# A change to a kernel

A Trainium2 kernel in raw Bass. Each change is traced through the code before it is run; then its result is given, and at the end why.

## The kernel

This version passes the check below. Parts that the changes do not touch are left out, as marked.

~~~python
# ... lines 1 to 4 stand in the diff
BF16 = mybir.dt.bfloat16
F32R = mybir.dt.float32r
ALU = mybir.AluOpType
ACT = mybir.ActivationFunctionType
AX_X = mybir.AxisListType.X
P = 128
BANK = 512
EPS = 1e-5
HEADS = 16
class Chain:
    def __init__(self, engine, sem, done=0):
        self.engine, self.sem, self.done = engine, sem, done
    def __call__(self, instruction):
        self.done = self.done + 1
        instruction.then_inc(self.sem, 1)
        self.engine.wait_ge(self.sem, self.done)
def attention_and_butterfly_ffn(nc, x, w_qkv, b_qk_columns, b_v, w_exp, b_exp, up_planes, up_bias_columns, down_planes,
                                w_con_t, b_con, down_bias, out):
    B, N, D = x.shape
    HD = D // HEADS
    KD = D // P
    TILES = B * N // P
    CT = BANK // P
    CHUNKS = TILES // CT
    HID = w_exp.shape[1]
    HT = HID // P
    STAGES = up_planes.shape[0]
    PAIRS = HID // 2
    QB = 2048
    SUPER = B * N * HEADS // QB
    QG = QB // BANK
    QT = QB // P
    KT = N // P
# ... lines 38 to 56 stand in the diff
    out_tiles = out.rearrange("b (t p) d -> p (b t) d", p=P)
    with ExitStack() as ctx:
        before_ffn = ctx.enter_context(ExitStack())
        def sb(name, shape, dt=F32, until=ctx):
            return until.enter_context(nc.sbuf_tensor(name, shape, dt))
        def sem(name):
            return ctx.enter_context(nc.semaphore(name))
        psum = ctx.enter_context(nc.psum_tensor("psum", [P, 8, BANK], F32))
# ... lines 65 to 70 left out
        w_down_t = sb("w_down_t", [P, KD, HID])
        planes = sb("planes", [P, 2, 4, PAIRS], until=before_ffn)
# ... lines 73 to 78 stand in the diff
        wqkv = sb("wqkv", [P, KD, 3 * D], until=prepare)
        bqk = sb("bqk", [P, 2 * KD], until=prepare)
        bv = sb("bv", [P, D], until=prepare)
        btail = sb("btail", [P, 2, D], until=prepare)
        stats = sb("stats", [P, 2 * CT, 6], until=prepare)
        mv = sb("mv", [P, 2 * CT, 2], until=prepare)
        std = sb("std", [P, 2, CT], until=prepare)
        rstd = sb("rstd", [P, 2, CT], until=prepare)
        eps = sb("eps", [P, 1], until=prepare)
        wait_slot = sb("wait_slot", [P, 1], until=prepare)
        xn = sb("xn", [P, 2 * CT, D], until=prepare)
# ... lines 90 to 98 stand in the diff
                for first, part, copies in ((0, 0, 2), (2, 1, 1)):
                    src = q_dram[part:part + 1, rows, QB * half:QB * half + QB].to_broadcast([copies, HD, QB])
                    dst = q_rows[slot][lower + HD * first:lower + HD * (first + copies), :].bitcast(F32)
                    sp.dma_start(dst, src).then_inc(s_q[slot], 16)
        def load_k(sp, head, slot):
            rows = bass.ds(HD * head, HD)
            for half in range(2):
                for first, count in ((0, 2), (2, 1)):
# ... lines 107 to 112 stand in the diff
        s_x = [sem(f"x_loaded{n}") for n in range(2)]
        s_moments = sem("moments_done")
# ... lines 115 to 118 left out
        s_xt_ps = sem("xt_transposed")
        s_xt = sem("xt_copied")
# ... lines 121 to 126 stand in the diff
        s_v_out = [sem(f"v_stored{n}") for n in range(2)]
        s_xt_out = [sem(f"xt_stored{n}") for n in range(2)]
        def from_chunk(m):
# ... lines 130 to 143 stand in the diff
                nc.gpsimd.memset(ident[:, :], 0.0).then_inc(s_ident, 1)
# ... lines 145 to 153 left out
                nc.gpsimd.tensor_tensor(btail[:, 0, :], btail[:, 0, :], btail[:, 1, :], ALU.add).then_inc(s_res, 1)
# ... lines 155 to 161 left out
            def _(sp):
# ... lines 163 to 172 left out
                def step(c, i, p, before, left):
# ... lines 174 to 179 stand in the diff
                        sp.wait_ge(s_moments, 2 * CT * (c + 3))
                        sp.dma_start(y[:, bass.ds(CT * c + 4 * CT, CT), :],
                                     x_tiles[:, bass.ds(CT * c + 4 * CT, CT), :]).then_inc(s_x[p], 16)
                    b, of_row = c // (CHUNKS // B), c % (CHUNKS // B)
                    sp.wait_ge(s_xt, KD * c + KD)
                    sp.dma_start(xnt_dram[:, :, bass.ds(BANK * c, BANK)], xnt[:, KD * p:KD * p + KD, :]).then_inc(s_xt_out[p], 16)
                    for m in range(2 * KD):
                        sp.wait_ge(s_parts, 2 * KD * c + m + 1)
                        rows = bass.ds(D * b + P * (m % KD), P)
# ... lines 189 to 198 stand in the diff
                    act.wait_ge(s_moments, 2 * CT * c + 2 * CT)
# ... lines 200 to 205 left out
                for k in range(KD):
                    nc.scalar.copy(xnt[:, k, :], ps_xt[:, k, :]).then_inc(s_xt, 1)
                act.wait_ge(s_w, 16 * 5)
                def step(c, i, p, before, left):
                    def copy_next(q):
# ... lines 211 to 214 left out
                        for k in range(KD):
                            nc.scalar.copy(xnt[:, KD * q + k, :], ps_xt[:, k, :]).then_inc(s_xt, 1)
                    for m in range(2 * KD):
                        if m == KD and left > 1:
                            copy_next(1 - p)
                        act.wait_ge(s_qk_ps, 2 * KD * c + m + 1)
                        if before:
                            act.wait_ge(s_parts_out[m], 16 * c)
                        nc.scalar.activation(in_chunk_order(m, parts[:, PARTS * m, :]), from_chunk(m),
# ... lines 224 to 230 stand in the diff
                    return y[:, bass.ds(CT * c + t, 1), :].rearrange("p o d -> p (o d)")
# ... lines 232 to 255 left out
                def low_part(c, m):
                    dve.wait_ge(s_high, 2 * KD * c + m + 1)
                    high = in_chunk_order(m, parts[:, PARTS * m, :].bitcast(F32))
                    nc.vector.scalar_tensor_tensor(in_chunk_order(m, parts[:, PARTS * m + 1, :]), from_chunk(m),
                                                   bqk[:, m:m + 1], high, ALU.add, ALU.subtract).then_inc(s_parts, 1)
                def step(c, i, p, before, left):
                    if left > 2:
                        moments(c + 2, i + 1, p)
                    for m in range(KD):
# ... lines 265 to 272 stand in the diff
                        dve.wait_ge(s_v_ps, 2 * c + t + 1)
                        dst = v_sb[:, HEADS * p:HEADS * p + HEADS, 2 * HD * t:2 * HD * t + 2 * HD]
# ... lines 275 to 281 stand in the diff
                    pe.wait_ge(s_xn, CT * c + CT)
                    if not first:
                        pe.wait_ge(s_xt, KD * c)
                    for k in range(KD):
                        for t in range(CT):
                            last = nc.tensor.transpose(ps_xt[:, k, P * t:P * t + P],
                                                       xn[:, CT * p + t, P * k:P * k + P], ident[:, :])
                    last.then_inc(s_xt_ps, 1)
# ... lines 290 to 292 left out
                def step(c, i, p, before, left):
# ... lines 294 to 296 left out
                    for m in range(2 * KD):
                        if m == KD and left > 1:
                            transposes(c + 1, 1 - p)
                        for k in range(KD):
                            last = nc.tensor.matmul(ps_qk[:, m, :], wqkv[:, k, P * m:P * m + P],
                                                    xnt[:, KD * p + k, :], start=(k == 0), stop=(k == KD - 1))
                        last.then_inc(s_qk_ps, 1)
                    if before:
                        pe.wait_ge(s_v, 2 * c)
                    for t in range(CT):
                        for k in range(KD):
                            last = nc.tensor.matmul(ps_v[:, t // 2, (t % 2) * D:(t % 2) * D + D],
                                                    xnt[:, KD * p + k, P * t:P * t + P],
# ... lines 310 to 361 stand in the diff
            for p in range(2):
                engine.wait_ge(s_v_out[p], 16 * CHUNKS // 2)
                engine.wait_ge(s_xt_out[p], 16 * CHUNKS // 2)
        with nc.Block() as block:
            @block.gpsimd
            def _(pool):
                wait_for_stores(pool)
                nc.gpsimd.memset(probs[0:MAX_PARTS, 0, :], 1.0).then_inc(s_ones, 1)
                ones = Chain(pool, s_set)
                ones(nc.gpsimd.memset(v_cols[:, :, HD:HD + 1], 1.0))
                ones(nc.gpsimd.memset(v_cols[:, :, HD + 1:VW], 0.0))
                chain = Chain(pool, s_fold)
                chain(nc.gpsimd.memset(w_up[:, 2, :], 0.0))
# ... lines 375 to 419 stand in the diff
                sp.wait_ge(s_ones, 1)
                for slot in range(2):
# ... lines 422 to 472 stand in the diff
                    nc.vector.tensor_copy(neg_parts[:, 0:QT], neg_max[:, :]).then_inc(s_fin, 1)
                def low_part(m):
# ... lines 475 to 628 stand in the diff
        xn_low = sb("xn_low", [P, 2 * KD, BANK], F32R)
        gelus = sb("gelus", [P, 2, BANK])
        hidden_high = sb("hidden_high", [P, HT, BANK], F32R)
        hidden_low = sb("hidden_low", [P, HT, BANK], F32R)
# ... lines 633 to 671 left out
                def step(c, p, more=True):
                    if more:
                        sp.wait_ge(s_xp, c + 1)
                        load(c + 2, p)
                    sp.wait_ge(s_d, c + 1)
                    tiles = bass.ds(CT * c, CT)
                    sp.dma_start(out_tiles[:, tiles, :], y[:, tiles, :]).then_inc(s_out, 16)
# ... lines 679 to 727 left out
                def step(c, i, p, first):
                    up(c, i, p, first)
                    down(c, p, first)
# ... lines 731 to 737 left out
                def step(c, i, p, first):
                    for m in range(HT):
                        act.wait_ge(s_h_ps, HT * c + m + 1)
                        if not first or m >= 2:
                            act.wait_ge(s_h_low, HT * c + m - 1)
                        nc.scalar.activation(gelus[:, m % 2, :], ps_h[:, m % 4, :], ACT.Gelu,
                                             bias=bias_up[:, 1, m:m + 1]).then_inc(s_h, 1)
                        act.wait_ge(s_h, HT * c + m + 1)
                        nc.scalar.copy(hidden_high[:, m, :], gelus[:, m % 2, :]).then_inc(s_h_high, 1)
# ... lines 747 to 776 left out
                def step(c, i, p, left):
                    for m in range(HT):
                        dve.wait_ge(s_h_high, HT * c + m + 1)
                        nc.vector.tensor_tensor(hidden_low[:, m, :], gelus[:, m % 2, :], hidden_high[:, m, :].bitcast(F32),
                                                ALU.subtract).then_inc(s_h_low, 1)
                    if left > 1:
                        split_xn(c + 1, i + p, 1 - p)
                    dve.wait_ge(s_d_ps, c + 1)
                    tiles = y[:, bass.ds(CT * c, CT), :]
                    nc.vector.tensor_tensor(tiles, ps_d[:, :, 0:D], tiles, ALU.add).then_inc(s_d, 1)
# ... lines 787 to 791 left out
def kernel(L0_attn_x, L0_attn_W_qkv, L0_attn_b_qkv, L0_ffn_W_exp, L0_ffn_b_exp, L0_ffn_up_weights, L0_ffn_up_bias,
# ... lines 793 to 800 left out
    D = L0_attn_x.shape[-1]
# ... lines 802 to 812 left out
    for name, a in data.items():
        a = np.ascontiguousarray(a)
        arrays[f"in_{name}"] = a
        args.append(nc.dram_tensor(f"in_{name}", a.shape, mybir.dt.from_np(a.dtype), kind="ExternalInput").ap())
# ... lines 817 to 821 left out
~~~

## The check

Each version is built for the chip and then run in the instruction-level simulator with its race detector on. The run must end, and the outputs must be finite and agree with the reference within bounds. A version can fail by a data race, a semaphore race, a deadlock, NaN or inf, wrong values, a read of memory that it has not written, or a refusal by the build. The simulator fills memory that was never written with NaN and refuses most reads of bytes that still belong to an earlier tile.

## Change 1, to the kernel above

~~~diff
--- before.py
+++ after.py
@@ -1,4 +1,5 @@
 from contextlib import ExitStack
+from itertools import accumulate
 import concourse.bass as bass
 from concourse import mybir
 F32 = mybir.dt.float32
@@ -38,19 +39,22 @@
     PARTS = 2
     ROWS = 3 * HD
     VW = 32
-    REGIONS = QT * N // (2 * BANK)
     MAX_PARTS = 2
     HALF_N = N // 2
     HALF_P = P // 2
     UNITS = KT // 2
     EXPS = QG * KT
-    ITEMS = REGIONS + 1
-    TURN_POS = 4
-    AHEAD = 14
-    BEHIND = 4
-    LEAD = 6
+    PIECES = N // BANK
+    TILES_ALL = SUPER * QT
+    UNITS_ALL = SUPER * UNITS
+    TURN_TILE = 2
+    AHEAD = QT + 5
+    COLUMNS = PIECES - 1
+    WEIGHT_OPS = 36
+    LOWEST = -3.4e38
     q_dram = nc.dram_tensor("q_parts", [PARTS, B * D, N], F32, kind="Internal").ap()
     k_dram = nc.dram_tensor("k_parts", [PARTS, B * D, N], F32, kind="Internal").ap()
+    diff_dram = nc.dram_tensor("k_difference_parts", [PARTS, B * D, BANK], F32, kind="Internal").ap()
     v_dram = nc.dram_tensor("v_columns", [B * HEADS, P, KT, HD], F32, kind="Internal").ap()
     xnt_dram = nc.dram_tensor("xn_transposed", [P, KD, B * N], F32, kind="Internal").ap()
     x_tiles = x.rearrange("b (t p) d -> p (b t) d", p=P)
@@ -73,6 +77,7 @@
         fold = sb("fold", [P, 3, PAIRS], until=before_ffn)
         q_rows = [sb("q_rows0", [P, QB], F32R, until=before_ffn)]
         k_rows = [sb("k_rows0", [P, HALF_N], F32R, until=before_ffn)]
+        k_diff = [sb("k_diff0", [P, BANK], F32R, until=before_ffn)]
         prepare = ctx.enter_context(ExitStack())
         def row(vector, n=P):
             return vector.rearrange("(a d) -> a d", a=1).to_broadcast([n, vector.shape[0]])
@@ -90,9 +95,11 @@
         xnt = sb("xnt", [P, 2 * KD, BANK], until=prepare)
         v_sb = sb("v_sb", [P, 2 * HEADS, CT * HD], until=prepare)
         parts = sb("parts", [P, 2 * KD * PARTS, BANK], F32R, until=prepare)
+        k_kept = sb("k_kept", [P, KD, BANK], until=prepare)
+        diff_parts = sb("diff_parts", [P, KD * PARTS, BANK], F32R, until=prepare)
         s_q = [sem(f"q_rows_loaded{n}") for n in range(4)]
         s_k = [sem(f"k_rows_loaded{n}") for n in range(2)]
-        LOADS = 4
+        LOADS, K_LOADS = 4, 6
         def load_q(sp, head, half, slot):
             rows = bass.ds(HD * head, HD)
             for lower in (0, HALF_P):
@@ -107,6 +114,10 @@
                     src = k_dram[0:count, rows, HALF_N * half:HALF_N * half + HALF_N]
                     lower = HALF_P * half + HD * first
                     sp.dma_start(k_rows[slot][lower:lower + HD * count, :].bitcast(F32), src).then_inc(s_k[slot], 16)
+            for first, count in ((0, 2), (2, 1)):
+                lower = HALF_P + HD * first
+                sp.dma_start(k_diff[slot][lower:lower + HD * count, :].bitcast(F32), diff_dram[0:count, rows, :])\
+                  .then_inc(s_k[slot], 16)
         ps_xt, ps_qk, ps_v = psum[:, 0:2, :], psum[:, 2:6, :], psum[:, 6:8, :]
         s_w = sem("weights_loaded")
         s_ident = sem("ident_made")
@@ -121,6 +132,11 @@
         s_qk_ps = sem("qk_multiplied")
         s_high = sem("high_part_done")
         s_parts = sem("parts_done")
+        s_kept = sem("k_kept")
+        s_diff = sem("k_difference_done")
+        s_diff_high = sem("k_difference_high_part")
+        s_diff_low = sem("k_difference_split")
+        s_diff_out = sem("k_difference_stored")
         s_v_ps = sem("v_multiplied")
         s_v = sem("v_done")
         s_parts_out = [sem(f"parts_stored{n}") for n in range(2 * KD)]
@@ -130,14 +146,11 @@
             return ps_qk[:, m, :].rearrange("p (k t) -> p k t", t=QT) if m < KD else ps_qk[:, m, :]
         def in_chunk_order(m, dst):
             return dst.rearrange("p (t k) -> p k t", t=QT) if m < KD else dst
-        def chunk_loop(engine, step):
-            for p in range(2):
-                step(p, 0, p, p, CHUNKS - p)
-            with engine.Fori(1, CHUNKS // 2 - 2) as i:
-                for p in range(2):
-                    step(2 * i + p, i, p, 2, CHUNKS)
-            for c in range(CHUNKS - 4, CHUNKS):
-                step(c, c // 2, c % 2, 2, CHUNKS - c)
+        def chunk_loop(step):
+            for c in range(CHUNKS):
+                step(c, c // 2, c % 2, min(c, 2), CHUNKS - c)
+        IN_ROW = CHUNKS // B
+        DIFF_FROM, DIFF_TO = IN_ROW - 2, IN_ROW - 1
         with nc.Block() as block:
             @block.gpsimd
             def _(pool):
@@ -174,6 +187,7 @@
                     if left == 4:
                         for m in range(2 * KD):
                             sp.wait_ge(s_parts_out[m], 16 * (CHUNKS // B))
+                        sp.wait_ge(s_diff_out, 16 * KD)
                         load_k(sp, 0, 0)
                         load_q(sp, 0, 0, 0)
                     if left > 4:
@@ -189,10 +203,16 @@
                         dst = (q_dram if m < KD else k_dram)[:, rows, bass.ds(BANK * of_row, BANK)]
                         sp.dma_start(dst.rearrange("n r k -> r n k"), parts[:, PARTS * m:PARTS * m + PARTS, :].bitcast(F32))\
                           .then_inc(s_parts_out[m], 16)
+                    if of_row == DIFF_TO:
+                        for k in range(KD):
+                            sp.wait_ge(s_diff_low, KD * b + k + 1)
+                            rows = bass.ds(D * b + P * k, P)
+                            sp.dma_start(diff_dram[:, rows, :].rearrange("n r k -> r n k"),
+                                         diff_parts[:, PARTS * k:PARTS * k + PARTS, :].bitcast(F32)).then_inc(s_diff_out, 16)
                     sp.wait_ge(s_v, 2 * c + 2)
                     dst = v_dram[bass.ds(HEADS * b, HEADS), :, bass.ds(CT * of_row, CT), :].rearrange("h p t d -> p h (t d)")
                     sp.dma_start(dst, v_sb[:, HEADS * p:HEADS * p + HEADS, :]).then_inc(s_v_out[p], 16)
-                chunk_loop(sp, step)
+                chunk_loop(step)
             @block.scalar
             def _(act):
                 def deviation(c, p):
@@ -224,7 +244,14 @@
                                              ACT.Identity, bias=bqk[:, m:m + 1]).then_inc(s_high, 1)
                     if left > 2:
                         deviation(c + 2, p)
-                chunk_loop(act, step)
+                    b, of_row = c // IN_ROW, c % IN_ROW
+                    if of_row == DIFF_TO:
+                        for k in range(KD):
+                            act.wait_ge(s_diff, KD * b + k + 1)
+                            if b > 0:
+                                act.wait_ge(s_diff_out, 16 * KD * b)
+                            nc.scalar.copy(diff_parts[:, PARTS * k, :], k_kept[:, k, :]).then_inc(s_diff_high, 1)
+                chunk_loop(step)
             @block.vector
             def _(dve):
                 def x_tile(c, t):
@@ -265,8 +292,22 @@
                         low_part(c, m)
                     if left > 2:
                         normalise(c + 2, p)
+                    b, of_row = c // IN_ROW, c % IN_ROW
                     for m in range(KD, 2 * KD):
+                        k = m - KD
+                        if of_row == DIFF_FROM:
+                            dve.wait_ge(s_high, 2 * KD * c + m + 1)
+                            nc.vector.tensor_copy(k_kept[:, k, :], ps_qk[:, m, :]).then_inc(s_kept, 1)
+                        if of_row == DIFF_TO:
+                            dve.wait_ge(s_high, 2 * KD * c + m + 1)
+                            dve.wait_ge(s_kept, KD * b + k + 1)
+                            nc.vector.tensor_tensor(k_kept[:, k, :], k_kept[:, k, :], ps_qk[:, m, :], ALU.subtract).then_inc(s_diff, 1)
                         low_part(c, m)
+                    if of_row == DIFF_TO:
+                        for k in range(KD):
+                            dve.wait_ge(s_diff_high, KD * b + k + 1)
+                            nc.vector.tensor_tensor(diff_parts[:, PARTS * k + 1, :], k_kept[:, k, :],
+                                                    diff_parts[:, PARTS * k, :].bitcast(F32), ALU.subtract).then_inc(s_diff_low, 1)
                     if before > 1:
                         dve.wait_ge(s_v_out[p], 16 * i)
                     for t in range(2):
@@ -275,7 +316,7 @@
                         nc.vector.tensor_tensor(dst.rearrange("p h (t d) -> p t h d", d=HD),
                                                 ps_v[:, t, :].rearrange("p (t h d) -> p t h d", t=2, d=HD), bv_pair, ALU.add)\
                           .then_inc(s_v, 1)
-                chunk_loop(dve, step)
+                chunk_loop(step)
             @block.tensor
             def _(pe):
                 def transposes(c, p, first=False):
@@ -310,52 +351,65 @@
                                                     wqkv[:, k, 2 * D:3 * D], start=(k == 0), stop=(k == KD - 1))
                         if t % 2:
                             last.then_inc(s_v_ps, 1)
-                chunk_loop(pe, step)
+                chunk_loop(step)
         prepare.close()
         probs = sb("probs", [P, 4, QG * BANK], until=before_ffn)
         v_cols = sb("v_cols", [P, 2 * KT, VW], until=before_ffn)
         q_rows += [sb(f"q_rows{n}", [P, QB], F32R, until=before_ffn) for n in range(1, 4)]
         k_rows += [sb("k_rows1", [P, HALF_N], F32R, until=before_ffn)]
+        k_diff += [sb("k_diff1", [P, BANK], F32R, until=before_ffn)]
         o_t = sb("o_t", [P, QT, VW], until=before_ffn)
-        maxima = sb("maxima", [P, 2, REGIONS], until=before_ffn)
+        maxima = sb("maxima", [P, 2, QT * COLUMNS], until=before_ffn)
         neg_max = sb("neg_max", [P, QT], until=before_ffn)
         neg_parts = sb("neg_parts", [P, MAX_PARTS * QT], BF16, until=before_ffn)
         neg_rows = sb("neg_rows", [MAX_PARTS * QT, P], F32R, until=before_ffn)
         recip = sb("recip", [P, QT], until=before_ffn)
-        ps_max = [psum[:, 0:2, :], psum[:, 2:4, :]]
-        ps_s = psum[:, 4:7, :]
+        spill = sb("spill", [P, 2, BANK], until=before_ffn)
+        merged = sb("merged", [P, BANK], BF16, until=before_ffn)
+        ps_s = psum[:, 0:4, :]
+        ps_max = psum[:, 4:7, :]
         ps_o = psum[:, 7, :]
-        def score_bank(c, e):
-            return (EXPS * c + e) % 3
-        def taken_back(c, e):
-            return 2 if c == 0 and e < 2 else 3
-        def item(m, pos):
-            return ITEMS * m + pos - 1
-        def slot_of(m, pos):
-            return (m + pos + 1) % 2
-        def region_at(pos):
-            return pos if pos < TURN_POS else pos - 1
+        PIECE = [(1, 0), (1, 1), (0, 0), (1, 2), (0, 1), (0, 2), (1, 3), (0, 3)]
+        DIFFERENCE, MERGED = 3, 6
+        SCORE = [(r // 2 % 2, 2 * (r // 4) + r % 2) for r in range(2 * QG)]
+        LAST_OF_HALF = [max(r for r in range(2 * QG) if SCORE[r][0] == h) for h in range(2)]
+        use_of, by_vector, by_scalar = {}, [], []
+        def use(what, vector):
+            use_of[what] = len(by_vector)
+            by_vector.append(int(vector))
+            by_scalar.append(int(not vector))
+        use((0, DIFFERENCE), False)
+        for n in range(TILES_ALL + TURN_TILE + 1):
+            if n % QT == TURN_TILE and n > QT:
+                use(("neg", n // QT - 1), True)
+            for j in range(PIECES if n < TILES_ALL else 0):
+                if j != DIFFERENCE:
+                    use((n, j), True)
+                elif n + 1 < TILES_ALL:
+                    use((n + 1, j), False)
+        vector_uses, scalar_uses = list(accumulate(by_vector)), list(accumulate(by_scalar))
+        def region(n):
+            return ps_max[:, n % 3, :]
         s_ones = sem("k_ones_made")
         s_ones_in = sem("k_ones_in_place")
         s_vc = [sem(f"v_cols_loaded{n}") for n in range(2)]
         s_set = sem("constants_set")
         s_region = sem("region_multiplied")
-        s_region_free = sem("region_slot_free")
+        s_region_free = sem("region_reduced")
+        s_diff_ps = sem("difference_multiplied")
+        s_spilled = sem("difference_rectified")
         s_fin = sem("maxima_finished")
         s_neg_in = sem("neg_rows_in_place")
         s_score = sem("scores_multiplied")
         s_exp = sem("exps_done")
         s_pv = sem("probs_used")
         s_o_free = sem("sums_transposed")
-        s_evac = sem("sums_taken")
+        s_recip = sem("sums_inverted")
+        s_evac = sem("sums_added")
         s_plane = [sem(f"planes_loaded{n}") for n in range(2)]
         s_wld = sem("ffn_weights_loaded")
         s_fold = sem("pool_chain")
         FIN = 3
-        EVAC = 3
-        def superblocks(engine, step):
-            for s in range(SUPER):
-                step(s, s % 4, s // 4, s >= SUPER - 4)
         def wait_for_stores(engine):
             for m in range(2 * KD):
                 engine.wait_ge(s_parts_out[m], 16 * CHUNKS)
@@ -375,45 +429,66 @@
                 pool.dma_start(w_up[:, 0:KD, :], w_exp.rearrange("(k p) n -> p k n", p=P)).then_inc(s_wld, 16)
                 pool.dma_start(w_up[0:1, 2, :], row(b_exp, 1)).then_inc(s_wld, 16)
                 pool.dma_start(w_down_t[:, :, :], w_con_t.rearrange("(k p) n -> p k n", p=P)).then_inc(s_wld, 16)
-                pool.wait_ge(s_wld, 48)
                 turns = [(w_up, 3, up_planes, s) for s in range(STAGES)]
                 turns += [(w_down_t, KD, down_planes, s) for s in reversed(range(STAGES))]
+                rows_of_turns = [(n, r) for n, turn in enumerate(turns) for r in range(turn[1])]
+                mult, add = ALU.mult, ALU.add
                 def load_planes(n):
                     _, _, src, s = turns[n]
                     flat = src[s].rearrange("a b k -> (a b k)")
                     pool.dma_start(planes[:, n % 2, :, :].rearrange("p a k -> p (a k)"), row(flat)).then_inc(s_plane[n % 2], 16)
+                def fold_weights(k):
+                    n, r = rows_of_turns[k // 6]
+                    w, _, _, s = turns[n]
+                    stride, down = 2 ** s, w is w_down_t
+                    pair = w[:, :, :].rearrange("p r (n two s) -> p r n two s", two=2, s=stride)
+                    a, b = pair[:, r, :, 0, :], pair[:, r, :, 1, :]
+                    def plane(to, of):
+                        index = 2 * of + to if down else 2 * to + of
+                        return planes[:, n % 2, index, :].rearrange("p (n s) -> p n s", s=stride)
+                    def tmp(q):
+                        return fold[:, q, :].rearrange("p (n s) -> p n s", s=stride)
+                    if k % 6 == 0:
+                        if r == 0:
+                            if n + 1 < len(turns):
+                                load_planes(n + 1)
+                            if n == 0:
+                                pool.wait_ge(s_wld, 48)
+                            pool.wait_ge(s_plane[n % 2], 16 * (n // 2 + 1))
+                        nc.gpsimd.tensor_tensor(tmp(0), a, plane(0, 0), mult).then_inc(s_fold, 1)
+                        chain.done += 1
+                    if k % 6 == 1:
+                        nc.gpsimd.tensor_tensor(tmp(1), b, plane(0, 1), mult).then_inc(s_fold, 1)
+                        chain.done += 1
+                    if k % 6 == 2:
+                        chain(nc.gpsimd.tensor_tensor(tmp(2), a, plane(1, 0), mult))
+                    if k % 6 == 3:
+                        chain(nc.gpsimd.tensor_tensor(a, tmp(0), tmp(1), add))
+                    if k % 6 == 4:
+                        chain(nc.gpsimd.tensor_tensor(tmp(0), b, plane(1, 1), mult))
+                    if k % 6 == 5:
+                        chain(nc.gpsimd.tensor_tensor(b, tmp(2), tmp(0), add))
+                def scale_and_add(s):
+                    pool.wait_ge(s_recip, s + 1)
+                    dims = o_t[:, :, 0:HD]
+                    chain(nc.gpsimd.tensor_tensor(dims, dims, recip[:, :].unsqueeze(2).to_broadcast([P, QT, HD]), ALU.mult))
+                    dst = y[:, s:s + 1, :].rearrange("p o (t d) -> p (o t) d", d=HD)
+                    nc.gpsimd.tensor_tensor(dst, dst, dims, ALU.add).then_inc(s_evac, 1)
                 load_planes(0)
-                for n, (w, rows, _, s) in enumerate(turns):
-                    if n + 1 < len(turns):
-                        load_planes(n + 1)
-                    pool.wait_ge(s_plane[n % 2], 16 * (n // 2 + 1))
-                    stride = 2 ** s
-                    pair = w[:, :, :].rearrange("p r (n two s) -> p r n two s", two=2, s=stride)
-                    down = w is w_down_t
-                    for r in range(rows):
-                        a, b = pair[:, r, :, 0, :], pair[:, r, :, 1, :]
-                        def plane(to, of):
-                            index = 2 * of + to if down else 2 * to + of
-                            return planes[:, n % 2, index, :].rearrange("p (n s) -> p n s", s=stride)
-                        def tmp(q):
-                            return fold[:, q, :].rearrange("p (n s) -> p n s", s=stride)
-                        mult, add = ALU.mult, ALU.add
-                        nc.gpsimd.tensor_tensor(tmp(0), a, plane(0, 0), mult).then_inc(s_fold, 1)
-                        nc.gpsimd.tensor_tensor(tmp(1), b, plane(0, 1), mult).then_inc(s_fold, 1)
-                        chain.done += 2
-                        chain(nc.gpsimd.tensor_tensor(tmp(2), a, plane(1, 0), mult))
-                        chain(nc.gpsimd.tensor_tensor(a, tmp(0), tmp(1), add))
-                        chain(nc.gpsimd.tensor_tensor(tmp(0), b, plane(1, 1), mult))
-                        chain(nc.gpsimd.tensor_tensor(b, tmp(2), tmp(0), add))
+                for s in range(SUPER):
+                    for k in range(WEIGHT_OPS * s, min(WEIGHT_OPS * s + WEIGHT_OPS, 6 * len(rows_of_turns))):
+                        fold_weights(k)
+                    scale_and_add(s)
+                pool.wait_ge(s_evac, SUPER)
             @block.sync
             def _(sp):
                 def load_v(n, slot):
                     src = v_dram[bass.ds(n, 1), :, :, :].rearrange("o p t d -> (o p) t d")
                     sp.dma_start(v_cols[:, KT * slot:KT * slot + KT, 0:HD], src).then_inc(s_vc[slot], 16)
-                def place_neg(n, slot, pos=TURN_POS):
-                    sp.wait_ge(s_region_free, item(n + 1, pos) + 3)
+                def place_neg(m):
+                    sp.wait_ge(s_region_free, vector_uses[use_of["neg", m]])
                     for lower in (0, HALF_P):
-                        dst = q_rows[slot][lower + ROWS:lower + ROWS + MAX_PARTS, :].bitcast(F32)
+                        dst = q_rows[m % 4][lower + ROWS:lower + ROWS + MAX_PARTS, :].bitcast(F32)
                         sp.dma_start(dst, neg_rows[:, :].bitcast(F32)).then_inc(s_neg_in, 16)
                 wait_for_stores(sp)
                 load_q(sp, 0, 1, 1)
@@ -422,51 +497,77 @@
                     for lower in (0, HALF_P):
                         dst = k_rows[slot][lower + ROWS:lower + ROWS + MAX_PARTS, :].bitcast(F32)
                         sp.dma_start(dst, probs[0:MAX_PARTS, 0, :]).then_inc(s_ones_in, 16)
+                sp.wait_ge(s_set, 2)
                 load_v(0, 0)
-                place_neg(0, 0)
-                def step(s, c, i, last):
-                    head = 2 * i + c // 2 + 1
-                    more = not (last and c >= 2)
-                    sp.wait_ge(s_exp, EXPS * s + 4)
+                place_neg(0)
+                for s in range(SUPER):
+                    head, more = s // 2 + 1, s + 2 < SUPER
+                    if s > 0:
+                        sp.wait_ge(s_exp, EXPS * s)
                     if more:
-                        load_q(sp, head, c % 2, (c + 2) % 4)
-                    if more and c % 2 == 0:
-                        load_k(sp, head, (c // 2 + 1) % 2)
-                        sp.wait_ge(s_pv, KT * s + 4)
-                        load_v(head, (c // 2 + 1) % 2)
-                    if not (last and c == 3):
-                        place_neg(s + 1, (c + 1) % 4, 0 if last and c == 2 else TURN_POS)
-                superblocks(sp, step)
+                        load_q(sp, head, s % 2, (s + 2) % 4)
+                    if more and s % 2 == 0:
+                        load_k(sp, head, head % 2)
+                        if s > 0:
+                            sp.wait_ge(s_pv, KT * s)
+                        load_v(head, head % 2)
+                    if s + 1 < SUPER:
+                        place_neg(s + 1)
                 sp.wait_ge(s_neg_in, 2 * 16 * SUPER)
+                sp.wait_ge(s_ones_in, 16 * 4)
                 for n in range(4):
                     sp.wait_ge(s_q[n], 16 * LOADS * SUPER // 4)
                 for n in range(2):
-                    sp.wait_ge(s_k[n], 16 * LOADS * SUPER // 4)
+                    sp.wait_ge(s_k[n], 16 * K_LOADS * SUPER // 4)
                     sp.wait_ge(s_vc[n], 16 * SUPER // 4)
             @block.scalar
             def _(act):
-                def step(s, c, i, last):
-                    for u in range(UNITS):
-                        for g in range(QG):
-                            for half in range(2):
-                                e = 2 * QG * u + 2 * g + half
-                                if g == 0:
-                                    act.wait_ge(s_pv, KT * s + 2 * u + half + 1)
-                                act.wait_ge(s_score, EXPS * s + e + 1)
-                                nc.scalar.activation(probs[:, (2 * u + half) % 4, BANK * g:BANK * g + BANK],
-                                                     ps_s[:, score_bank(c, e), :], ACT.Exp).then_inc(s_exp, 1)
-                superblocks(act, step)
+                def exp(u, r):
+                    half, g = SCORE[r]
+                    if g == 0 and u >= 2:
+                        act.wait_ge(s_pv, 2 * (u - 2) + half + 1)
+                    act.wait_ge(s_score, 2 * QG * u + r + 1)
+                    nc.scalar.activation(probs[:, 2 * (u % 2) + half, BANK * g:BANK * g + BANK],
+                                         ps_s[:, r % 4, :], ACT.Exp).then_inc(s_exp, 1)
+                def rectify(n):
+                    act.wait_ge(s_diff_ps, n + 1)
+                    if n >= 2:
+                        act.wait_ge(s_region_free, vector_uses[use_of[n - 2, MERGED]])
+                    nc.scalar.activation(spill[:, n % 2, :], region(use_of[n, DIFFERENCE]), ACT.Relu).then_inc(s_spilled, 1)
+                for n in range(AHEAD):
+                    rectify(n)
+                act.wait_ge(s_ones_in, 16 * 4)
+                for r in range(QG):
+                    exp(0, r)
+                rectify(AHEAD)
+                for r in range(QG, 2 * QG):
+                    exp(0, r)
+                for u in range(UNITS_ALL):
+                    if u + 1 < UNITS_ALL:
+                        for r in range(QG):
+                            exp(u + 1, r)
+                    if u + AHEAD + 1 < TILES_ALL:
+                        rectify(u + AHEAD + 1)
+                    if u + 1 < UNITS_ALL:
+                        for r in range(QG, 2 * QG):
+                            exp(u + 1, r)
             @block.vector
             def _(dve):
-                for n, (signal, count) in enumerate(((s_region_free, 2), (s_exp, 4), (s_pv, 4), (s_o_free, 1), (s_evac, 1))):
-                    nc.vector.memset(recip[:, n:n + 1], 0.0).then_inc(signal, count)
-                def reduce_region(n, number, slot, parity):
-                    dve.wait_ge(s_region, number + 1)
-                    nc.vector.tensor_reduce(maxima[:, parity, n:n + 1], ps_max[slot].rearrange("p a b -> p (a b)"),
-                                            axis=AX_X, op=ALU.max).then_inc(s_region_free, 1)
-                def negate(m, number, parity):
-                    dve.wait_ge(s_region_free, number + 3)
-                    nc.vector.tensor_reduce(neg_max[:, :], maxima[:, parity, :].rearrange("p (t r) -> p t r", t=QT),
+                def reduce_piece(n, j):
+                    use = use_of[n, j]
+                    column = COLUMNS * (n % QT) + j - (j > DIFFERENCE)
+                    largest = maxima[:, n // QT % 2, column:column + 1]
+                    if j == MERGED:
+                        dve.wait_ge(s_spilled, n + 1)
+                        dve.wait_ge(s_region, vector_uses[use])
+                        nc.vector.tensor_tensor_reduce(merged[:, :], region(use), spill[:, n % 2, :], 1.0, LOWEST,
+                                                       ALU.add, ALU.max, accum_out=largest).then_inc(s_region_free, 1)
+                    else:
+                        dve.wait_ge(s_region, vector_uses[use])
+                        nc.vector.tensor_reduce(largest, region(use), axis=AX_X, op=ALU.max).then_inc(s_region_free, 1)
+                def negate(m):
+                    dve.wait_ge(s_region_free, vector_uses[use_of[QT * m + QT - 1, PIECES - 1]])
+                    nc.vector.tensor_reduce(neg_max[:, :], maxima[:, m % 2, :].rearrange("p (t r) -> p t r", t=QT),
                                             axis=AX_X, op=ALU.max, negate=True).then_inc(s_fin, 1)
                 def high_part(m):
                     dve.wait_ge(s_fin, FIN * m + 1)
@@ -475,154 +576,130 @@
                     dve.wait_ge(s_fin, FIN * m + 2)
                     nc.vector.tensor_tensor(neg_parts[:, QT:2 * QT], neg_max[:, :], neg_parts[:, 0:QT],
                                             ALU.subtract).then_inc(s_fin, 1)
-                def copy_rows(m, number, slot, first=False):
-                    if not first:
+                def copy_rows(m):
+                    use = use_of["neg", m]
+                    if m > 0:
                         dve.wait_ge(s_neg_in, 2 * 16 * m)
-                    dve.wait_ge(s_region, number + 1)
-                    turned = ps_max[slot][0:MAX_PARTS * QT, 0, 0:P // 2].bitcast(BF16)
+                    dve.wait_ge(s_region, vector_uses[use])
+                    turned = region(use)[0:MAX_PARTS * QT, 0:P // 2].bitcast(BF16)
                     nc.vector.tensor_copy(neg_rows[:, :], turned).then_inc(s_region_free, 1)
-                def handle(m, even, pos, first=False):
-                    if pos == TURN_POS:
-                        copy_rows(m - 1, item(m, pos), slot_of(even, pos), first)
-                    else:
-                        reduce_region(region_at(pos), item(m, pos), slot_of(even, pos), even)
-                    if pos == 0:
-                        negate(m - 1, item(m, 0) - 1, 1 - even)
-                    if pos == 1:
-                        high_part(m - 1)
-                    if pos == 2:
-                        low_part(m - 1)
                 def turn(s):
-                    dve.wait_ge(s_pv, KT * s + KT + 4)
-                    dve.wait_ge(s_evac, EVAC * s + 1)
+                    dve.wait_ge(s_pv, KT * s + KT)
+                    if s > 0:
+                        dve.wait_ge(s_evac, s)
                     nc.vector.transpose(o_t[:, :, :].rearrange("p t v -> p (t v)"), ps_o).then_inc(s_o_free, 1)
                 def invert(s):
-                    dve.wait_ge(s_o_free, s + 2)
-                    nc.vector.reciprocal(recip[:, :], o_t[:, :, HD]).then_inc(s_evac, 1)
-                def scale(s):
-                    dve.wait_ge(s_evac, EVAC * s + 2)
-                    dims = o_t[:, :, 0:HD]
-                    nc.vector.tensor_tensor(dims, dims, recip[:, :].unsqueeze(2).to_broadcast([P, QT, HD]), ALU.mult)\
-                      .then_inc(s_evac, 1)
-                def add(s):
-                    dve.wait_ge(s_evac, EVAC * s + 3)
-                    dst = y[:, bass.ds(s, 1), :].rearrange("p o (t d) -> p (o t) d", d=HD)
-                    nc.vector.tensor_tensor(dst, dst, o_t[:, :, 0:HD], ALU.add).then_inc(s_evac, 1)
-                for n in range(REGIONS):
-                    reduce_region(n, n, n % 2, 0)
-                for pos in range(AHEAD + BEHIND):
-                    handle(1, 1, pos, first=True)
-                def step(s, c, i, last):
-                    for r in range(ITEMS):
-                        d, pos = divmod(AHEAD + BEHIND + r, ITEMS)
-                        to = c + 1 + d
-                        if not last or to < 4:
-                            handle(s + 1 + d, to % 2, pos)
-                        elif to == 4 and r == ITEMS - BEHIND - 2:
-                            m = SUPER - 1
-                            negate(m, item(SUPER, 0) - 1, 1)
-                            high_part(m)
-                            low_part(m)
-                            copy_rows(m, item(SUPER, 0), slot_of(0, 0))
-                        if r == ITEMS - BEHIND - 1:
-                            turn(s)
-                        if r == ITEMS - BEHIND:
-                            invert(s)
-                        if r == ITEMS - BEHIND + 1:
-                            scale(s)
-                        if r == ITEMS - BEHIND + 2:
-                            add(s)
-                superblocks(dve, step)
+                    dve.wait_ge(s_o_free, s + 1)
+                    nc.vector.reciprocal(recip[:, :], o_t[:, :, HD]).then_inc(s_recip, 1)
+                for n in range(TILES_ALL + AHEAD + 1):
+                    m, t = divmod(n, QT)
+                    s, u = divmod(n - AHEAD, QT)
+                    if m > 0 and t == TURN_TILE and m <= SUPER:
+                        copy_rows(m - 1)
+                    for j in range(PIECES):
+                        if n < TILES_ALL and j != DIFFERENCE:
+                            reduce_piece(n, j)
+                        if 0 < m <= SUPER and t == 1:
+                            if j == 1:
+                                negate(m - 1)
+                            if j == 2:
+                                high_part(m - 1)
+                            if j == 4:
+                                low_part(m - 1)
+                        if s > 0 and u == 0 and j == 1:
+                            invert(s - 1)
+                    if s >= 0 and u == QT - 1:
+                        turn(s)
             @block.tensor
             def _(pe):
-                def region_half(c, pos, slot, half):
-                    t, keys = region_at(pos) // 4, region_at(pos) % 4 * BANK
-                    lower = HALF_P * half
-                    return nc.tensor.matmul(ps_max[slot][:, half, :], q_rows[c][lower:lower + ROWS, P * t:P * t + P],
-                                            k_rows[c // 2][lower:lower + ROWS, keys:keys + BANK], start=True, stop=True)
-                def neg_to_rows(m, number, slot):
+                def free_region(use):
+                    if use >= 3 and by_vector[use - 3]:
+                        pe.wait_ge(s_region_free, vector_uses[use - 3])
+                    if use >= 3 and by_scalar[use - 3]:
+                        pe.wait_ge(s_spilled, scalar_uses[use - 3])
+                def piece(n, j):
+                    if j == DIFFERENCE:
+                        n += 1
+                    if n >= TILES_ALL:
+                        return
+                    m, t = divmod(n, QT)
+                    if t == 0 and j == DIFFERENCE:
+                        pe.wait_ge(s_q[m % 4], 16 * LOADS * (m // 4 + 1))
+                        pe.wait_ge(s_k[m // 2 % 2], 16 * K_LOADS * (m // 4 + 1))
+                    half, chunk = PIECE[j]
+                    lower, at = HALF_P * half, m // 2 % 2
+                    keys = k_diff[at] if j == DIFFERENCE else k_rows[at][:, BANK * chunk:BANK * chunk + BANK]
+                    free_region(use_of[n, j])
+                    nc.tensor.matmul(region(use_of[n, j]), q_rows[m % 4][lower:lower + ROWS, P * t:P * t + P],
+                                     keys[lower:lower + ROWS, :], start=True, stop=True)\
+                      .then_inc(s_diff_ps if j == DIFFERENCE else s_region, 1)
+                def neg_to_rows(m):
+                    use = use_of["neg", m]
                     pe.wait_ge(s_fin, FIN * (m + 1))
-                    pe.wait_ge(s_region_free, number + 1)
-                    turned = ps_max[slot][0:MAX_PARTS * QT, 0, 0:P // 2].bitcast(BF16)
+                    free_region(use)
+                    turned = region(use)[0:MAX_PARTS * QT, 0:P // 2].bitcast(BF16)
                     nc.tensor.transpose(turned, neg_parts[:, :], ident_bf[:, :]).then_inc(s_region, 1)
-                def score(s, c, e, first=False):
-                    u, g, half = e // (2 * QG), e // 2 % QG, e % 2
-                    if e == 0:
+                def score(u, r):
+                    if u >= UNITS_ALL:
+                        return
+                    s, e = u // UNITS, 2 * QG * u + r
+                    half, g = SCORE[r]
+                    if u % UNITS == 0 and r == 0:
                         pe.wait_ge(s_neg_in, 2 * 16 * (s + 1))
-                    if not first or e > 2:
-                        pe.wait_ge(s_exp, EXPS * s + e - taken_back(c, e) + 1 + 4)
-                    lower = HALF_P * half
-                    nc.tensor.matmul(ps_s[:, score_bank(c, e), :],
-                                     k_rows[c // 2][lower:lower + ROWS + MAX_PARTS, P * u:P * u + P],
-                                     q_rows[c][lower:lower + ROWS + MAX_PARTS, BANK * g:BANK * g + BANK],
+                    if e >= 4:
+                        pe.wait_ge(s_exp, e - 3)
+                    lower, key = HALF_P * half, P * (u % UNITS)
+                    nc.tensor.matmul(ps_s[:, r % 4, :], k_rows[s // 2 % 2][lower:lower + ROWS + MAX_PARTS, key:key + P],
+                                     q_rows[s % 4][lower:lower + ROWS + MAX_PARTS, BANK * g:BANK * g + BANK],
                                      start=True, stop=True).then_inc(s_score, 1)
-                def sums(s, c, u, half):
-                    if u == 0 and half == 0:
-                        pe.wait_ge(s_o_free, s + 1)
-                    pe.wait_ge(s_exp, EXPS * s + 2 * QG * u + 2 * QG - 1 + half + 4)
+                def sums(u, half):
+                    s, at = divmod(u, UNITS)
+                    head = s // 2
+                    if at == 0 and half == 0:
+                        if s > 0:
+                            pe.wait_ge(s_o_free, s)
+                        pe.wait_ge(s_vc[head % 2], 16 * (head // 2 + 1))
+                    pe.wait_ge(s_exp, 2 * QG * u + LAST_OF_HALF[half] + 1)
                     for g in range(QG):
-                        last = nc.tensor.matmul(ps_o[VW * g:VW * g + VW, :], v_cols[:, KT * (c // 2) + UNITS * half + u, :],
-                                                probs[:, (2 * u + half) % 4, BANK * g:BANK * g + BANK],
-                                                start=(u == 0 and half == 0), stop=(u == UNITS - 1 and half == 1))
+                        last = nc.tensor.matmul(ps_o[VW * g:VW * g + VW, :], v_cols[:, KT * (head % 2) + UNITS * half + at, :],
+                                                probs[:, 2 * (u % 2) + half, BANK * g:BANK * g + BANK],
+                                                start=(at == 0 and half == 0), stop=(at == UNITS - 1 and half == 1))
                     last.then_inc(s_pv, 1)
-                pe.wait_ge(s_k[0], 16 * LOADS)
-                pe.wait_ge(s_q[0], 16 * LOADS)
-                for n in range(REGIONS):
-                    pe.wait_ge(s_region_free, n + 1)
-                    pos = n if n < TURN_POS else n + 1
-                    region_half(0, pos, n % 2, 0)
-                    region_half(0, pos, n % 2, 1).then_inc(s_region, 1)
-                pe.wait_ge(s_q[1], 16 * LOADS)
-                for pos in range(AHEAD):
-                    number, slot = item(1, pos), slot_of(1, pos)
-                    if pos == TURN_POS:
-                        neg_to_rows(0, number, slot)
-                    else:
-                        pe.wait_ge(s_region_free, number + 1)
-                        region_half(1, pos, slot, 0)
-                        region_half(1, pos, slot, 1).then_inc(s_region, 1)
-                    if pos == AHEAD - 4:
+                piece(-1, DIFFERENCE)
+                for n in range(AHEAD):
+                    if n == QT + TURN_TILE:
+                        neg_to_rows(0)
+                    for j in range(PIECES):
+                        piece(n, j)
+                    if n == AHEAD - 2:
                         pe.wait_ge(s_ones_in, 16 * 4)
-                        for e in range(3):
-                            score(0, 0, e, first=True)
+                        for r in range(QG):
+                            score(0, r)
+                for r in range(QG, 2 * QG):
+                    score(0, r)
                 pe.wait_ge(s_set, 2)
-                for e in range(3, LEAD):
-                    score(0, 0, e, first=True)
-                def step(s, c, i, last):
-                    if c % 2 == 0:
-                        pe.wait_ge(s_vc[c // 2], 16 * (i + 1))
-                    done = 0
-                    for k in range(REGIONS):
-                        d, pos = divmod(AHEAD + done, ITEMS)
-                        to = c + 1 + d
-                        if pos == TURN_POS and not (last and to >= 4):
-                            neg_to_rows(s + d, item(s + 1 + d, pos), slot_of(to, pos))
-                            done += 1
-                            pos += 1
-                        if last and to == 4 and k == REGIONS - 6:
-                            neg_to_rows(SUPER - 1, item(SUPER, 0), slot_of(0, 0))
-                        region = not (last and to >= 4)
-                        done += 1
-                        e = 2 * k + LEAD
-                        s1, c1, e1 = (s, c, e) if e < EXPS else (s + 1, (c + 1) % 4, e - EXPS)
-                        more = e < EXPS or not (last and c == 3)
-                        if more:
-                            score(s1, c1, e1)
-                        if region:
-                            if d == 1 and pos == 0:
-                                pe.wait_ge(s_q[to % 4], 16 * LOADS * (i + 1 + to // 4))
-                                pe.wait_ge(s_k[to // 2 % 2], 16 * LOADS * (i + 1 + to // 4))
-                            number, slot = item(s + 1 + d, pos), slot_of(to, pos)
-                            pe.wait_ge(s_region_free, number + 1)
-                            region_half(to % 4, pos, slot, 1)
-                            region_half(to % 4, pos, slot, 0).then_inc(s_region, 1)
-                        if more:
-                            score(s1, c1, e1 + 1)
-                        if k % 4 == 1:
-                            sums(s, c, k // 4, 0)
-                        if k % 4 == 3:
-                            sums(s, c, k // 4, 1)
-                superblocks(pe, step)
+                for u in range(UNITS_ALL):
+                    n = u + AHEAD
+                    if n % QT == TURN_TILE and n // QT <= SUPER:
+                        neg_to_rows(n // QT - 1)
+                    piece(n, 0)
+                    score(u + 1, 0)
+                    piece(n, 1)
+                    score(u + 1, 1)
+                    score(u + 1, 2)
+                    piece(n, 2)
+                    score(u + 1, 3)
+                    sums(u, 0)
+                    piece(n, 3)
+                    piece(n, 4)
+                    score(u + 1, 4)
+                    score(u + 1, 5)
+                    piece(n, 5)
+                    score(u + 1, 6)
+                    score(u + 1, 7)
+                    piece(n, 6)
+                    piece(n, 7)
+                    sums(u, 1)
         before_ffn.close()
         xnt2 = sb("xnt2", [P, 2 * KD, BANK])
         xn_high = sb("xn_high", [P, 2 * KD, BANK], F32R)
~~~

### Trace

1. The diff, hunk by hunk.
- Header: `accumulate` imported; new constants and DRAM `diff_dram`.
- Buffers: `k_diff0` until `before_ffn`, `k_kept` and `diff_parts` until `prepare`; `load_k` gains two DMAs (`K_LOADS` 6).
- Semaphores `s_kept`, `s_diff`, `s_diff_high`, `s_diff_low`, `s_diff_out`; `chunk_loop` becomes a plain Python loop.
- sp, ACT and DVE chunk steps gain the difference of key chunks and its store.
- Attention: `ps_s` takes banks 0-3, `ps_max` banks 4-6 as three rotating regions; new `spill`, `merged`, `k_diff1`; use tables.
- Pool: folding is sliced per superblock; `scale_and_add` moves to Pool.
- sp, ACT, DVE and PE attention loops are rewritten.

2. Sizes. The old `region_at(pos) % 4 * BANK` with `REGIONS = QT * N // (2 * BANK)` fits N=4096, and `ps_v` holds two D per bank, so D=256, HD=16, KD=2. Then QT=16, PIECES=8, COLUMNS=7, KT=32, UNITS=16, IN_ROW=8, AHEAD=21. With B=2, CHUNKS=16, SUPER=64. B=1 would not fit the existing wait at `left == 4`.

3. Is the arithmetic sound? max(s6,s7) = s7 + relu(s6-s7). `k_kept` takes chunk 6, then subtracts chunk 7; the bias cancels. Piece 3 is (1,2), chunk 6, replaced by `k_diff`; piece 6 is (1,3), chunk 7. The rows high, low, high of `k_diff` match those of `load_k`. `column = ... j - (j > DIFFERENCE)` gives 0..6. The sum is right, and LOWEST is finite in fp32.

4. Difference in the first block, b=0, c=6 and 7. DVE copies `ps_qk` after `s_high`, so ACT has finished that bank. At c=7 it waits `s_kept` 1 and 2, subtracts, and increments `s_diff`. ACT waits `s_diff`, writes the high part; DVE waits `s_diff_high` and writes the low part; sp waits `s_diff_low` and issues two stores, each 16 on `s_diff_out`. For b=1 at c=15, ACT waits `s_diff_out` at 32 before overwriting `diff_parts`. Buffers inside the block are ordered.

5. Head 0's loads: at c=12 (`left == 4`) sp waits `s_diff_out` at 32, the two stores of c=7. That covers batch 0.

6. Who waits for batch 1's stores? They are issued at c=15, and bring `s_diff_out` to 64. The printed waits on it are `sp.wait_ge(s_diff_out, 16 * KD)`, which is 32, and `act.wait_ge(s_diff_out, 16 * KD * b)`, which is 32 for b=1 and precedes those stores. `wait_for_stores` waits `s_parts_out`, `s_v_out` and `s_xt_out`; it has no line for `s_diff_out`. The semaphore is new, so no unchanged left-out line can name it. Nothing awaits 64.

7. What touches those bytes afterwards? `load_k` for head 16, issued at s=30, reads `diff_dram[0:count, rows, :]` at rows 256 onward, exactly what c=15 stores. That is a DRAM read after write.
Also `prepare.close()` frees `diff_parts`, which a store may still be reading. Before it lie about 54.6 KB of prepare buffers (6144+1024+2048+3·8192+16384+4096 and small ones); the new block stacks `probs` 32768, `v_cols` 8192, then three `q_rows` of 8192. If the stack is reused in order, `diff_parts` falls on `q_rows2` and `q_rows3`, which DMAs write at s=0 and s=1.

8. Can another order close it? All these DMAs are issued by sp. The later `v_dram` store of c=15 is awaited through `s_v_out`, and its increment is on the same queue. The Trainium skill's DMA page says semaphore increments are strongly ordered behind earlier writes of the same SDMA engine, so on silicon, with both copies on all 16 engines, the v store's semaphore may cover the earlier one. The same page says two DMAs through one engine or queue are not ordered for a dependent read and that the completion semaphore is what orders them. A detector working on declared semaphores has no edge here. The other stores are each awaited by their own semaphore.

9. Region rotation. Use 0 is (0,D); tile 0 uses 1..8 with (1,D) at 4. PE issues `piece(-1, DIFFERENCE)`, then j=0..7 with j=3 meaning the next tile: the same order. DVE takes the others in order, ACT the differences. Neg uses come at n=18, 34, ..., TILES_ALL+2, matched by `neg_to_rows` and `copy_rows`. `free_region` waits on use-3, by `s_region_free` or `s_spilled`. Banks stay ordered.

10. Deadlock at the start. PE issues score(0,0..3) after n=19, waiting `s_neg_in` 32. DVE runs negate(0) at n=17 and copy_rows(0) at n=18, and sp places the rows. ACT has rectify(0..20) behind it, then exp(0,0..3). PE piece(20,6) waits for rectify(21), which needs piece(20,3) and exp(0,0..3), both earlier. It advances.

11. A middle trip, u=15, n=36: score(16,7) needs `s_exp` at 132, exp(16,3); exp(16,2) needs `s_pv` 30, sums(14,1), past. rectify(37) needs piece(36,3), issued before score(16,4), and merged 35. sums(15,0) needs exp(15,5), past. DVE turn(0) waits `s_pv` 32 after tile 36's pieces, which PE needs first. The last trip: n=TILES_ALL+21 gives s=SUPER, u=0, so invert(63) runs and Pool finishes. No cycle appears.

12. Pool: `turn(s)` waits `s_evac` at s, so `o_t` is free; `invert` comes after `s_o_free`; Pool waits `s_recip`. Folding slices of 36 are whole groups of six, and each `chain` wait covers its operands. Planes slot n+1 reloads only after turn n-1's last chain. No SBUF hazard remains, and Pool touches no PSUM.

13. Legality. `tensor_tensor_reduce` reads one PSUM and one SBUF input, and its accumulator is fp32; the builder's signature cannot be confirmed here. `spill` is released by merged n-2, `merged` by the region chain. Space: y and weight sizes stand partly in left-out lines, so the total cannot be formed; with HID=1024 and small constants of about 832 bytes it would come near 212352 of about 212,800, fitting. HID is not printed.

14. Weighing. The finding of steps 6 to 8 exists on every schedule: the last two `s_diff_out` stores have no waiter before `load_k` reads their DRAM rows and before their SBUF source is reused. Only a detector that credits same-queue completion order would let it through. Space and the reduce call are lesser risks. The forecast is a data race.

Verdict before the run: it fails with a data race (chance of passing: 36 in 100).

### Result

The version passed the check. It also gave the right result on a Trainium2 chip.

## Why change 1 passed

A near version failed with a data race:

~~~text
PsumBankConflict: PSUM bank conflict (core 0): Activation READ(psum) and the earlier DVE READ(psum) both use PSUM bank 4, partitions 0-31, and nothing orders them: the earlier instruction is DVE instruction #317 and engine Activation is only synchronized with DVE instructions through #312.
Prior Instruction I-1167 : DVE TensorCopy wait:S[qk_multiplied]>=59 out=[dt.float32@k_kept_set:[[1024, 128], [1, 512]]] in=[dt.float32@psum_set+2048:[[4096, 128], [1, 512]]]  update:S[k_kept]++1
[cut]
~~~

From that version to this one:

~~~diff
--- before.py
+++ after.py
@@ -297,8 +297,8 @@
                         k = m - KD
                         if of_row == DIFF_FROM:
-                            dve.wait_ge(s_qk_ps, 2 * KD * c + m + 1)
+                            dve.wait_ge(s_high, 2 * KD * c + m + 1)
                             nc.vector.tensor_copy(k_kept[:, k, :], ps_qk[:, m, :]).then_inc(s_kept, 1)
                         if of_row == DIFF_TO:
-                            dve.wait_ge(s_qk_ps, 2 * KD * c + m + 1)
+                            dve.wait_ge(s_high, 2 * KD * c + m + 1)
                             dve.wait_ge(s_kept, KD * b + k + 1)
                             nc.vector.tensor_tensor(k_kept[:, k, :], k_kept[:, k, :], ps_qk[:, m, :], ALU.subtract).then_inc(s_diff, 1)
~~~

The riskiest new access is DVE's extra read of `ps_qk`, a bank that ACT also reads in `from_chunk(m)`. The line that keeps it right is `dve.wait_ge(s_high, 2 * KD * c + m + 1)`: `s_high` is incremented by ACT's activation on that bank, so DVE reads only after it.

The near version waited on `s_qk_ps` there, which says only that the matmul is done and releases ACT and DVE together. Its message names the pair. The wait value 59 is 2·2·14+2+1, so c=14, m=2; bank 4 is `ps_qk[:, 2, :]`, in `psum[:, 2:6, :]`. The DVE TensorCopy into `k_kept` and an Activation read meet there with no edge.

The first use, at c=6, is not named. Likely `normalise(c + 2, p)` covers it, since ACT issues `deviation(c + 2, p)` after its reads of chunk c; at c=14 `left` is 2 and both are skipped. The body of `normalise` is not shown.

The deciding rule comes from the message and from the Trainium skill's PSUM page, which counts two engines' reads of one bank and quadrant as a collision.

In this version `low_part` follows on DVE, so `s_parts` also covers the new read.

The trace in hindsight. Step 4 closed the deciding place correctly. Step 6 is true as far as it goes, but the hazard that steps 7, 8 and 14 draw from it is not there: "A detector working on declared semaphores has no edge here" was assumed, not shown.

The missing wait is real in the code: nothing waits for `s_diff_out` at 64, and the passing version has that too. But sp issues the `v_dram` store of c=15 after both difference stores, and `wait_for_stores` waits `s_v_out[p]` at `16 * CHUNKS // 2`, 128, before anything reads `diff_dram` again or reuses `diff_parts`.

The DMA page says that an engine's semaphore increment lands only after every earlier write of that engine. Both copies have 128 as their slowest dimension, so both use the same 16 engines, and 128 covers the earlier stores. Step 8 stated this and then set it aside for the rule on dependent DMAs with no completion wait, which is a different case. That the simulator credits the same order is likely; the run reports no race.

To carry over. When a second engine is given a read of a PSUM bank, check that its waits also cover the other reader's read, as a wait on that reader's increment does, and not only the matmul. When a store's own semaphore is never awaited, check whether a later awaited store on the same queue and the same 16 engines covers it.
